# A change to a kernel

A Trainium2 kernel in raw Bass. Each change is traced through the code before it is run; then its result is given, and at the end why.

## The inputs

The reference program's inputs, by name, type and shape:

~~~text
x: float32 [3125, 128]
src: int32 [50000]
dst: int32 [50000]
edge_attr_128: float32 [50000, 128]
edge_type_6: int32 [50000]
node_type_3: int32 [3125]
L0_gnn_Wk: float32 [2, 3, 128, 128]
L0_gnn_Wq: float32 [2, 3, 128, 128]
L0_gnn_Wv: float32 [2, 3, 128, 128]
L0_gnn_Wa: float32 [2, 3, 128, 128]
L0_gnn_W_att: float32 [2, 4, 6, 32, 32]
L0_gnn_W_msg: float32 [2, 4, 6, 32, 32]
L0_gnn_pri: float32 [2, 4, 6]
L0_gnn_skip: float32 [2, 3]
L0_gnn_ln_g: float32 [2, 128]
L0_gnn_ln_b: float32 [2, 128]
L0_gnn_agg_w: float32 [2]
L0_gnn_agg_g: float32 [128]
L0_gnn_agg_b: float32 [128]
L1_gnn_Wq: float32 [128, 128]
L1_gnn_bq: float32 [128]
L1_gnn_Wk: float32 [128, 128]
L1_gnn_bk: float32 [128]
L1_gnn_Wv: float32 [128, 128]
L1_gnn_bv: float32 [128]
L1_gnn_Wo: float32 [128, 128]
L1_gnn_bo: float32 [128]
L1_gnn_Wc: float32 [128, 8]
L1_gnn_bc: float32 [8]
L1_gnn_W1: float32 [128, 512]
L1_gnn_b1: float32 [512]
L1_gnn_W2: float32 [512, 128]
L1_gnn_b2: float32 [128]
L1_gnn_g1: float32 [128]
L1_gnn_be1: float32 [128]
L1_gnn_g2: float32 [128]
L1_gnn_be2: float32 [128]
~~~

## The kernel

This version passes the check below. Parts that the changes do not touch are left out, as marked.

~~~python
import math
from contextlib import ExitStack
import numpy as np
import concourse.bass as bass
from concourse import mybir
from concourse.alu_op_type import AluOpType as ALU
F32 = mybir.dt.float32
BF16 = mybir.dt.bfloat16
I32 = mybir.dt.int32
ACT = mybir.ActivationFunctionType
X = mybir.AxisListType.X
P = 128
D = 128
# ... lines 14 to 16 left out
CH = 7
# ... lines 18 to 23 left out
STEPS = TILES + BLOCKS - 1
TAIL = -(-STEPS // CH) - CHUNKS
LAG = -(-(CH + BLOCKS - 1) // CH) - 1
GROUP = 5
GROUPS = BLOCKS // GROUP
QUAD = 4
QUADS = TILES // QUAD
QUAD_LAG = -(-(QUAD + BLOCKS - 1) // QUAD) - 1
BANKS = QUAD_LAG + 1
QUAD_LAPS = QUADS // BANKS
QUAD_TAIL = STEPS // QUAD - QUADS
# ... lines 35 to 40 stand in the diff
EPS = 1e-5
HID = 4 * D
ROWS = ["ln_g0", "ln_g1", "ln_b0", "ln_b1", "agg_g", "agg_b", "bq", "bk", "bv", "bo", "b2", "g1", "be1", "g2", "be2"]
SCAN_LEN = 2 * CH
SCANS = TILES // SCAN_LEN
SCAN_ROWS = SCANS * HEADS0
# ... lines 47 to 50 left out
ROW = 2 * D + HEADS0
# ... lines 52 to 54 left out
class Group:
    def __init__(self, block, first, end, whole):
        self.block, self.first, self.end, self.whole = block, first, end, whole
        self.lo = max(0, int(edges_below(first, -1) // P))
        self.hi = REAL - 1 if end >= NODES else min(REAL - 1, int(edges_below(end, 1) // P))
        self.tiles = self.hi - self.lo + 1
        self.rows = self.tiles * HEADS0
# ... lines 62 to 78 left out
GROUPS_OF = make_groups()
# ... lines 80 to 86 left out
        tiles = range(q * QUAD, min(q * QUAD + QUAD, REAL))
# ... lines 88 to 100 left out
def wait(eng, sem, count):
    if not isinstance(count, int) or count > 0:
        eng.wait_ge(sem, count)
# ... lines 104 to 127 left out
def path_words(nc, eng, table, c, steps, per=CH):
# ... lines 129 to 154 left out
        self.base, self.n, self.per = self.start + i * per, 0, per
# ... lines 156 to 167 left out
    def sb(self, name, shape, dt=F32):
        return self.stack.enter_context(self.nc.sbuf_tensor(f"{self.name}_{name}", shape, dt))
    def ps(self, name, shape, dt=F32):
        return self.stack.enter_context(self.nc.psum_tensor(f"{self.name}_{name}", shape, dt))
    def sem(self, name):
        self.sems.append(self.nc.alloc_semaphore(f"{self.name}_{name}"))
        return self.sems[-1]
    def block(self):
        return self.nc.Block()
def load_inputs(nc, g):
    with Phase(nc, "load") as p:
# ... lines 179 to 198 left out
        with p.block() as block:
# ... lines 200 to 204 left out
            def _(act):
# ... lines 206 to 210 left out
                nc.scalar.activation(skipe[:], skip[:], ACT.Exp, scale=-1.0).then_inc(expd, 1)
                act.wait_ge(made, 2)
                nc.scalar.activation(small[:, 4:6], small[:, 2:4], ACT.Exp, accum_out=small[:, 6:7]).then_inc(expd, 1)
# ... lines 214 to 289 left out
def count_keys(nc, g, groups, before, name):
    G = groups
# ... lines 292 to 333 left out
def count_blocks(nc, g, starts, name):
    G, CT = BLOCKS, 2 * CH
    pairs = TILES // (2 * CT)
    with Phase(nc, name) as p:
# ... lines 338 to 340 left out
        sums = p.ps("sums", [P, 512])
# ... lines 342 to 369 left out
def place_keys(nc, g, groups, before, name, records_to=None, positions=None, edge_attributes=False):
    G = groups
    CT = 2 * CH if 2 * CH * G <= 512 else CH
    pairs = TILES // (2 * CT)
    with Phase(nc, name) as p:
# ... lines 375 to 385 left out
        chain, turn = p.sem("chain"), p.sem("turn")
# ... lines 387 to 395 left out
        with p.block() as block:
# ... lines 397 to 435 left out
            if edge_attributes:
# ... lines 437 to 446 left out
                def _(act):
                    with act.Fori(0, pairs) as i:
                        for h in range(2):
                            act.wait_ge(rows_out[h], i * 32)
                            for k in range(pieces):
                                act.wait_ge(ea_used[h][k // 2], i * 2 + k % 2 + 1)
                                nc.scalar.activation(edge_row[:, h, k * piece:(k + 1) * piece], edge_sums[k][0:HEADS1, 0:piece],
                                                     ACT.Identity, bias=g.bc[:]).then_inc(ea_kept[h], 1)
                            act.wait_ge(ea_kept[h], i * pieces + pieces)
                            for q in range(2):
                                act.dma_start(g.edge_rows[q, bass.ds(i * 2 + h, 1)].rearrange("c h l -> (c h) l"),
                                              edge_row[q * HEADS0:(q + 1) * HEADS0, h, :]).then_inc(rows_out[h], 16)
                    for h in range(2):
                        act.wait_ge(rows_out[h], pairs * 32)
            if records_to is not None:
                @block.scalar
                def _(act):
                    with act.Fori(0, pairs) as i:
                        for h in range(2):
                            act.wait_ge(scattered[h], i * (16 * CT))
                            act.sem_inc(turn, 1)
                            nc.scalar.copy(rec[:, h], g.rec[:, bass.ds((i * 2 + h) * CT, CT), :]).then_inc(copied[h], 1)
# ... lines 469 to 489 left out
def path_table(nc, g, starts, table, name):
    with Phase(nc, name) as p:
        made, counted = p.sem("made"), p.sem("counted")
        B, S = BLOCKS, STEPS
# ... lines 494 to 501 left out
        small, node, tiles = p.ps("small", [P, 512]), p.ps("node", [P, 512]), p.ps("tiles", [P, 512])
# ... lines 503 to 650 left out
def typed_tables(nc, g, layer, x, name, keys_at=0):
    with Phase(nc, name) as p:
        xm = p.sb("xm", [P, TYPES, D])
        xt = p.sb("xt", [P, TYPES, D])
        kvq = p.sb("kvq", [P, 3, D])
        tab = p.sb("tab", [P, RELS, 2, D])
        pt, pk, pvq = p.ps("pt", [P, 512]), p.ps("pk", [P, 512]), p.ps("pvq", [P, 512])
        pr = [p.ps(f"pr{j}", [P, 512]) for j in range(4)]
        masked, turned, xt_ready, projected = p.sem("masked"), p.sem("turned"), p.sem("xt_ready"), p.sem("projected")
        kvq_ready, related, tab_ready = p.sem("kvq_ready"), p.sem("related"), p.sem("tab_ready")
        tab_out, chain = p.sem("tab_out"), p.sem("chain")
        rest = p.sb("rest", [P, 1, D])
        half = RELS - 4
        with p.block() as block:
            @block.vector
            def _(dve):
                v, ch = nc.vector, Chain(dve, chain)
                def mask(b):
# ... lines 669 to 687 left out
            def _(pe):
# ... lines 689 to 695 left out
                def project(b):
# ... lines 697 to 753 left out
def local_targets(nc, g, name):
    T = TILES // 4
    with Phase(nc, name) as p:
        rows = p.sb("rows", [1, 2, STEPS])
# ... lines 758 to 761 left out
        tile_b, node_b, turned, picked, count = (p.ps(n, [P, 512]) for n in ("tile_b", "node_b", "turned", "picked", "count"))
# ... lines 763 to 794 left out
def turn_edge_scores(nc, g, name, to_columns):
    J, G, R, L = SCAN_LEN, 7, SCAN_ROWS, SCAN_LEN * P
    JG = J // G
    with Phase(nc, name) as p:
        rows = p.sb("rows", [R, L])
        columns = p.sb("columns", [P, J, SCANS, HEADS0])
        bank = [p.ps(f"bank{j}", [P, 512]) for j in range(G)]
# ... lines 802 to 804 left out
        with p.block() as block:
            @block.sync
            def _(sp):
                for q in range(2):
# ... lines 809 to 811 left out
                    else:
                        sp.wait_ge(made, (q + 1) * (1 + G))
                        sp.dma_start(in_dram[q], rows[:]).then_inc(moved, 16)
# ... lines 815 to 844 left out
def sort_edge_scores(nc, g):
    copy_over(nc, g.by_edge.rearrange("(t p) w -> p t w", p=P), g.edge_sc[:], "by_edge_out")
    with Phase(nc, "by_edge_in") as p:
        idx, rows = p.sb("idx", [P, 2, CH], I32), p.sb("rows", [P, 2, CH, HEADS1])
        indexed, turn = p.sem("indexed"), p.sem("turn")
        gathered, kept = [p.sem(f"gathered{h}") for h in range(2)], [p.sem(f"kept{h}") for h in range(2)]
        with p.block() as block:
            @block.scalar
            def _(act):
                with act.Fori(0, PAIRS) as i:
                    for h in range(2):
                        act.wait_ge(gathered[h], i * (16 * CH))
                        act.sem_inc(turn, 1)
                        nc.scalar.copy(idx[:, h, :], g.number[:, bass.ds((i * 2 + h) * CH, CH)]).then_inc(indexed, 1)
# ... lines 859 to 870 left out
            def _(dve):
                with dve.Fori(0, PAIRS) as i:
                    for h in range(2):
                        dve.wait_ge(gathered[h], i * (16 * CH) + 16 * CH)
                        dve.sem_inc(turn, 1)
                        nc.vector.tensor_copy(g.edge_sc[:, bass.ds((i * 2 + h) * CH, CH), :], rows[:, h]).then_inc(kept[h], 1)
# ... lines 877 to 900 left out
        for k, (_, _, node, slot) in enumerate(words):
# ... lines 902 to 908 left out
def gather_scores(nc, g, heads, with_values, tab, idx, near, name):
    H = heads
    W = 2 * D if with_values else D
    with Phase(nc, name) as p:
# ... lines 913 to 922 left out
        per = 16 * QUAD
# ... lines 924 to 926 left out
        with p.block() as block:
            @block.scalar
            def _(act):
                def quad(i, j, parity):
                    n = i * BANKS + j
                    ones.keep(act, multiplied, n, parity).then_inc(ones.copied, 1)
                    if not in_tail(i):
                        wait(act, gathered[j], i * per)
                        act.sem_inc(turn, 1)
                        nc.scalar.copy(cur[:, j, :], idx[:, bass.ds(n * QUAD, QUAD)]).then_inc(indexed, 1)
# ... lines 937 to 1007 left out
def segment_bounds(nc, g, name):
    H, J, G, R = HEADS0, SCAN_LEN, 7, SCAN_ROWS
    JG, L = J // G, J * P
    with Phase(nc, name) as p:
        seg = p.sb("seg", [R, L])
        columns = p.sb("columns", [P, J, SCANS, H])
        bank = [p.ps(f"bank{j}", [P, 512]) for j in range(G)]
# ... lines 1015 to 1043 left out
def segment_softmax(nc, g, group, name, scale=None):
    H = HEADS0
    J = SCAN_LEN
    G = 7
    JG = J // G
    L = J * P
    R = SCAN_ROWS
    with Phase(nc, name) as p:
# ... lines 1052 to 1061 left out
        bank = [p.ps(f"bank{j}", [P, 512]) for j in range(G)]
# ... lines 1063 to 1070 left out
        with p.block() as block:
# ... lines 1072 to 1076 left out
            def _(dve):
                v, ch = nc.vector, Chain(dve, made)
                if scale is not None:
                    v.tensor_scalar(by_scan[:], heads, scale, None, ALU.mult).then_inc(dve_note, 1)
# ... lines 1081 to 1160 left out
            def _(act):
# ... lines 1162 to 1166 left out
                nc.scalar.activation(seg[:], a[:], ACT.Exp).then_inc(act_done, 1)
# ... lines 1168 to 1172 left out
def aggregate(nc, g, table, name, weighted):
    width = D if weighted else MSG
    with Phase(nc, name) as p:
# ... lines 1176 to 1180 left out
        sums = p.ps("sums", [P, 7 * 512])
        blocks_of_sums = sums[:, 0:BLOCKS * D].rearrange("p (b d) -> p b d", d=D)
        landed = [p.sem(f"landed{j}") for j in range(RING)]
        cleared, zeroed, ready, marked, stepped = (p.sem(n) for n in ("cleared", "zeroed", "ready", "marked", "stepped"))
# ... lines 1185 to 1191 left out
        with p.block() as block:
# ... lines 1193 to 1224 left out
            else:
                @block.gpsimd
                def _(pool):
                    def weigh(i, j, steps):
                        pool.wait_ge(landed[j], i * 16 + 16)
                        rows = ring[:, j].rearrange("p t (h d) -> p t h d", h=HEADS0)
                        w = g.score[:, bass.ds((i * RING + j) * CH, CH), 0:HEADS0]
                        nc.gpsimd.tensor_tensor(rows, rows, spread(w, 3, D // HEADS0), ALU.mult)\
                            .then_inc(ready, 1)
                    laps(pool, weigh, tail=False, peel=False)
            @block.vector
            def _(dve):
# ... lines 1237 to 1240 left out
                def mark(i, j, steps):
# ... lines 1242 to 1249 left out
                    for k, (_, slot, node, _) in enumerate(path_words(nc, dve, table, c, steps)):
                        if k < VECTOR_STEPS:
                            ins = v.tensor_scalar(oh[:, h, k, :], flat(blocks[:, bass.ds(node, 1), :]),
# ... lines 1253 to 1260 left out
                v.tensor_copy(g.agg[:], blocks_of_sums).then_inc(kept, 1)
                dve.wait_ge(kept, 1)
            @block.tensor
            def _(pe):
                pe.wait_ge(cleared, 1)
                for j in range(7):
                    nc.tensor.matmul(sums[:, j * 512:(j + 1) * 512], zeros[:, 0:P], zeros[:], start=True, stop=True).then_inc(zeroed, 1)
                def chunk(i, j, steps):
                    c, h = i * RING + j, j % slots_of_ones
                    pe.wait_ge(marked, c + 1)
                    if weighted and not in_tail(i):
                        pe.wait_ge(ready, c + 1)
                    pe.sem_inc(turn, 1)
                    for k, (_, slot, node, _) in enumerate(path_words(nc, pe, table, c, steps)):
                        mm = nc.tensor.matmul(flat(blocks_of_sums[:, bass.ds(node, 1), :]), oh[:, h, k, :],
                                              flat(slots[:, bass.ds(slot, 1), 0:D]), start=False, stop=True, skip_group_check=True)
                    mm.then_inc(stepped, 1)
                laps(pe, chunk)
def make_plan(tables):
# ... lines 1280 to 1286 stand in the diff
            put(u + d, stage, k)
        soften = u + 5
        w = max(u + 4, weigh)
        for i in range(len(grp.parts())):
            put(w + i, "weigh", k, i)
# ... lines 1292 to 1304 stand in the diff
    for _i in range(len(_g.parts())):
        PART_AT[_k, _i] = len(PART_AT)
PARTS_TO = [PART_AT[k, len(g.parts()) - 1] + 1 for k, g in enumerate(GROUPS_OF)]
QUAD_PARTS = [max(PART_AT[k, i] + 1 for k, g in enumerate(GROUPS_OF) for i, (q, _, _) in enumerate(g.parts()) if q == Q)
              for Q in range(QUADS)]
BLOCK_PARTS = [max(PARTS_TO[k] for k, g in enumerate(GROUPS_OF) if g.block == b) for b in range(BLOCKS)]
SPLIT = [k for k, g in enumerate(GROUPS_OF) if not g.whole]
OH_RING = 74
HOTS = 3
WAYS = 32 + HEADS0
def make_oh_ring():
    at, old, pos = [], [], 0
    held = []
    for q, (_, n) in enumerate(QUAD_STEPS):
# ... lines 1319 to 1327 left out
def check_plan(plan):
    slot = {s: u for u, stages in plan.items() for s in stages}
# ... lines 1330 to 1342 left out
        def sb(name, shape, dt=F32):
            return stack.enter_context(nc.sbuf_tensor(f"win_{name}", shape, dt))
        n = len(GROUPS_OF)
        self.near = sb("near", [P, NEAR], BF16)
        self.mask = sb("mask", [P, n, P + 1], BF16)
        self.all = sb("all", [WAYS, n, MOST], BF16)
        self.only = sb("only", [P, len(SPLIT), P], BF16)
# ... lines 1350 to 1352 left out
def prepare_windows(nc, g, w):
    BANKS_OF = 4
    with Phase(nc, "windows") as p:
        steps, base = p.sb("steps", [P, NEAR], I32), p.sb("base", [P, NEAR])
        before, after = p.sb("before", [P, TILES], I32), p.sb("after", [P, TILES], I32)
# ... lines 1358 to 1363 left out
        bank = [p.ps(f"bank{h}", [P, 512]) for h in range(BANKS_OF)]
# ... lines 1365 to 1371 left out
        def keep(copy, k, done):
# ... lines 1373 to 1376 left out
            copy(w.mask[0:R, k, P:P + 1], b[0:R, 2 * P - 1:2 * P]).then_inc(done, 1)
        with p.block() as block:
# ... lines 1379 to 1429 left out
            def _(pe):
# ... lines 1431 to 1435 left out
                for k, grp in enumerate(GROUPS_OF):
# ... lines 1437 to 1439 left out
                    for a in range(2):
                        mm = t_.transpose(b[0:R, a * P:(a + 1) * P], spreads[:, a, at].rearrange("p t h -> p (t h)"), g.ident[:])
                    if k in SPLIT:
                        mm = t_.transpose(b[0:R, 2 * P:3 * P], limits[:, SPLIT.index(k), 0:grp.tiles].rearrange("p t h -> p (t h)"),
                                          g.ident[:])
                    mm.then_inc(turned, 1)
def stream_layer(nc, g, w, layer, x, y, tab_in, tab_out):
    tables = tab_out is not None
    plan = make_plan(tables)
# ... lines 1449 to 1451 left out
    with Phase(nc, f"stream{layer}") as p:
# ... lines 1453 to 1456 left out
        score = p.sb("score", [P, TILES, HEADS0])
# ... lines 1458 to 1462 left out
        carry = p.sb("carry", [P, 2])
        car = p.sb("car", [WAYS, MOST + 1])
        den = p.sb("den", [P, 2, HEADS0])
        agg, aggt = p.sb("agg", [P, D]), p.sb("aggt", [P, D])
# ... lines 1467 to 1475 stand in the diff
        turned_oh = p.ps("turned_oh", [P, WIDEST * P], BF16)
        sums = [p.ps(f"sums{h}", [P, 512]) for h in range(2)]
        soft = p.ps("soft", [P, 512])
        node_a, node_b = p.ps("node_a", [P, 512]), p.ps("node_b", [P, 512])
# ... lines 1480 to 1482 left out
        turned_s, ended, picked, carried, returned, lowered, raised, turned_p, kept_p, weighed, heated, added = (
            p.sem(n) for n in ("turned_s", "ended", "picked", "carried", "returned", "lowered", "raised", "turned_p", "kept_p",
                               "weighed", "heated", "added"))
        divided, turned_a, kept_a, rested, mixed, updated, spread_out, rooted, normed = (
# ... lines 1487 to 1493 stand in the diff
        kept_to = [0]
        for grp in GROUPS_OF:
            kept_to.append(kept_to[-1] + len(ring_runs(grp)))
        with p.block() as block:
# ... lines 1498 to 1507 left out
            def _(pe):
# ... lines 1509 to 1525 left out
                def stage(name, k, i=0):
                    if name in ("scores", "ends", "back", "probs"):
                        grp = GROUPS_OF[k]
                        R, T = grp.rows, grp.tiles
                    if name == "scores":
                        pe.wait_ge(summed, grp.hi // QUAD + 1)
                        wait(pe, lowered, k)
                        wait(pe, kept_p, kept_to[k])
                        t_.transpose(soft[0:R, 0:P], score[:, grp.lo:grp.hi + 1, :].rearrange("p t h -> p (t h)"), g.ident[:])\
                            .then_inc(turned_s, 1)
                    elif name == "ends":
# ... lines 1537 to 1540 left out
                    elif name == "back":
# ... lines 1542 to 1546 left out
                    elif name == "probs":
                        pe.wait_ge(raised, k + 1)
                        t_.transpose(soft[:, 2 * P:2 * P + R], expo[0:R, :], g.ident[0:R, 0:R]).then_inc(turned_p, 1)
                    elif name == "sum":
                        q, t0, t1 = GROUPS_OF[k].parts()[i]
                        n, b = PART_AT[k, i], GROUPS_OF[k].block
# ... lines 1553 to 1559 stand in the diff
                            mm = t_.matmul(sums[b % 2][:, 0:D + HEADS0], hot[:, n % HOTS, t - t0, :], ring[:, at_ring(t), D:ROW],
                                           start=(first and t == GROUPS_OF[k].lo), stop=(final and t == GROUPS_OF[k].hi))
# ... lines 1562 to 1579 stand in the diff
                            for t in range(TYPES):
                                wt = g.typed(a, layer + 1, t)
# ... lines 1582 to 1599 stand in the diff
                turn(0)
                for q in range(QUADS + 1):
                    for j in range(4):
                        if q < QUADS and j < len(tiles_of(q)):
                            if j == 0:
# ... lines 1605 to 1613 left out
            def _(dve):
                v, ch = nc.vector, Chain(dve, chain)
# ... lines 1616 to 1630 left out
                def reduce(q):
                    n = len(tiles_of(q))
                    dve.wait_ge(scored, q + 1)
                    v.tensor_reduce(score[:, q * QUAD:q * QUAD + n, :],
                                    prod[:, q % 2, 0:n].rearrange("p t (h d) -> p t h d", h=HEADS0), X, ALU.add).then_inc(summed, 1)
# ... lines 1636 to 1641 left out
                def stage(name, k, i=0):
                    if name in ("scores", "ends", "back"):
                        grp = GROUPS_OF[k]
# ... lines 1645 to 1657 left out
                    elif name == "back":
                        dve.wait_ge(returned, k + 1)
                        for a, one in enumerate((tile_of, tile_of[:, ::-1])):
# ... lines 1661 to 1670 left out
                    elif name == "weigh":
                        q, t0, t1 = GROUPS_OF[k].parts()[i]
                        at = slice(at_ring(t0), at_ring(t0) + t1 - t0 + 1)
                        dve.wait_ge(kept_p, kept_to[k + 1])
                        rows = lambda a: ring[:, at, a * D:(a + 1) * D].rearrange("p t (h d) -> p t h d", h=HEADS0)
                        v.tensor_tensor(rows(1), rows(0), spread(ring[:, at, 2 * D:ROW], 3, D // HEADS0), ALU.mult).then_inc(weighed, 1)
                    elif name == "divide":
                        dve.wait_ge(added, BLOCK_PARTS[k])
                        ch(v.tensor_scalar(den[:, 0], sums[k % 2][:, D:D + HEADS0], 0.5, None, ALU.max))
                        ch(v.reciprocal(den[:, 1], den[:, 0]))
                        wait(dve, turned_a, k)
                        v.tensor_tensor(agg[:].rearrange("p (h d) -> p h d", h=HEADS0),
                                        sums[k % 2][:, 0:D].rearrange("p (h d) -> p h d", h=HEADS0),
                                        spread(den[:, 1], 2, D // HEADS0), ALU.mult).then_inc(divided, 1)
                    elif name == "update":
# ... lines 1686 to 1692 stand in the diff
                            else:
                                to.then_inc(updated, 1)
                                dve.wait_ge(updated, k + 1)
                        ch(v.bn_stats(parts[:], new[:]))
                        wait(dve, rooted, k)
                        v.bn_aggr(mv[:], parts[:]).then_inc(spread_out, 1)
                    elif name == "normalise":
                        dve.wait_ge(rooted, k + 1)
                        ch(v.reciprocal(std[:, 1:2], std[:, 0:1]))
                        ch(v.scalar_tensor_tensor(shifted_new[:], new[:], mv[:, 0:1], g.row(f"ln_g{layer}"), ALU.subtract, ALU.mult))
                        v.scalar_tensor_tensor(y[:, k, :], shifted_new[:], std[:, 1:2], g.row(f"ln_b{layer}"), ALU.mult, ALU.add)\
                            .then_inc(normed, 1)
                    elif name == "project":
                        dve.wait_ge(kept_kvq, k + 1)
                        part = lambda a: g.q_parts[:, k:k + 1, a, :]
                        q = kvq[:, 2:3, :]
                        ch(v.tensor_scalar(part(0), q, 1.0, None, ALU.mult))
                        ch(v.tensor_tensor(left[:], q, part(0), ALU.subtract))
                        ch(v.tensor_scalar(part(1), left[:], 1.0, None, ALU.mult))
                        v.tensor_tensor(part(2), left[:], part(1), ALU.subtract).then_inc(parted, 1)
                def side(u):
                    for s in plan.get(u, ()):
# ... lines 1715 to 1723 stand in the diff
                    side(4 * q)
                    if q:
                        multiply(q - 1)
                    side(4 * q + 1)
                    if q:
# ... lines 1729 to 1735 left out
                dve.wait_ge(normed, BLOCKS)
                if tables:
                    dve.wait_ge(parted, BLOCKS)
            @block.scalar
            def _(act):
                s = nc.scalar
                def keep_turned(q):
# ... lines 1743 to 1745 left out
                    s.copy(oht[:, q % 2, 0:n * P], turned_oh[:, 0:n * P]).then_inc(copied, 1)
                def stage(name, k, i=0):
                    if name == "back":
                        R = GROUPS_OF[k].rows
                        act.wait_ge(lowered, k + 1)
                        wait(act, turned_p, k)
                        s.activation(expo[0:R], fw[0:R], ACT.Exp).then_inc(raised, 1)
                    elif name == "probs":
# ... lines 1754 to 1756 left out
                        for t0, t1 in ring_runs(GROUPS_OF[k]):
                            c = 2 * P + (t0 - GROUPS_OF[k].lo) * HEADS0
                            n = t1 - t0 + 1
                            s.copy(ring[:, at_ring(t0):at_ring(t0) + n, 2 * D:ROW],
                                   soft[:, c:c + n * HEADS0].rearrange("p (t h) -> p t h", h=HEADS0)).then_inc(kept_p, 1)
                    elif name == "weigh":
# ... lines 1763 to 1765 left out
                        act.wait_ge(marked, q + 1)
                        wait(act, added, n - HOTS + 1)
                        s.copy(hot[:, n % HOTS, 0:t1 - t0 + 1, :], oh[:, first:first + t1 - t0 + 1, :]).then_inc(heated, 1)
                    elif name == "turn_sums":
                        wait(act, updated, k)
# ... lines 1771 to 1810 stand in the diff
                    side(4 * q)
                    if q + 1 < QUADS:
                        keep_turned(q + 1)
                    for j in range(1, 4):
# ... lines 1815 to 1817 left out
            if tables:
                @block.sync
                def _(sp):
                    for b in range(BLOCKS):
                        sp.wait_ge(tab_ready, 4 * b + 4)
                        sp.dma_start(tab_out.rearrange("(n r) w -> n (r w)", r=RELS)[b * P:(b + 1) * P, :],
                                     tab[:].rearrange("p r a d -> p (r a d)")).then_inc(tab_sent, 16)
                    sp.wait_ge(tab_sent, BLOCKS * 16)
def typed_update(nc, g, layer, x, y):
    with Phase(nc, f"upd{layer}") as p:
        xm = p.sb("xm", [P, TYPES, GROUP, D])
        xt = p.sb("xt", [P, GROUP, TYPES, D])
# ... lines 1830 to 1832 left out
        masked, turned, xt_ready, projected = p.sem("masked"), p.sem("turned"), p.sem("xt_ready"), p.sem("projected")
        chain, updated = p.sem("chain"), p.sem("updated")
        with p.block() as block:
            @block.vector
            def _(dve):
                v, ch = nc.vector, Chain(dve, chain)
                ch(v.tensor_scalar(keep[:], g.gate[:, layer, :], -1.0, 2.0, ALU.mult, ALU.add))
                def mask(n):
                    wait(dve, turned, n)
                    for t in range(TYPES):
                        v.tensor_tensor(xm[:, t], g.agg[:, bass.ds(n * GROUP, GROUP), :],
                                        spread(g.mask[:, t, bass.ds(n * GROUP, GROUP)], 2, D), ALU.mult).then_inc(masked, 1)
                def update(n):
                    at = bass.ds(n * GROUP, GROUP)
                    wait(dve, updated, n)
# ... lines 1848 to 1851 left out
                    v.tensor_tensor(y[:, at, :], gated[:], rest[:], ALU.add).then_inc(updated, 1)
# ... lines 1853 to 1860 left out
            def _(pe):
                t_ = nc.tensor
                def turn_rows(n):
                    wait(pe, xt_ready, n)
                    pe.wait_ge(masked, n * TYPES + TYPES)
# ... lines 1866 to 1869 left out
                def project(n):
                    wait(pe, updated, n)
# ... lines 1872 to 1882 left out
            def _(act):
                with act.Fori(0, GROUPS) as n:
                    act.wait_ge(projected, n)
                    act.wait_ge(turned, n + 1)
                    nc.scalar.copy(xt[:].rearrange("p b t d -> p (b t d)"), pt[:, 0:GROUP * TYPES * D]).then_inc(xt_ready, 1)
def plain_tables(nc, g, x):
    with Phase(nc, "tab2") as p:
        xs, xt = p.sb("xs", [P, GROUP, D]), p.sb("xt", [P, GROUP, D])
# ... lines 1891 to 1894 left out
        qkv_ready, out, chain = p.sem("qkv_ready"), p.sem("out"), p.sem("chain")
        bias = g.rows[:, ROWS.index("bq") * D:(ROWS.index("bq") + 3) * D]
        with p.block() as block:
# ... lines 1898 to 1919 left out
            def _(pe):
# ... lines 1921 to 1926 left out
                def project(n):
# ... lines 1928 to 1938 left out
            def _(act):
                with act.Fori(0, GROUPS) as n:
                    act.wait_ge(projected, n)
                    act.wait_ge(turned, n + 1)
                    nc.scalar.copy(flat(xt[:]), pt[:, 0:GROUP * D]).then_inc(xt_ready, 1)
# ... lines 1944 to 1950 left out
def scatter_messages(nc, g):
    with Phase(nc, "msg") as p:
# ... lines 1953 to 1959 left out
        per = 16 * QUAD
# ... lines 1961 to 1963 left out
        with p.block() as block:
# ... lines 1965 to 2005 left out
            def _(act):
                act.wait_ge(cleared, 2)
                def quad(i, j, parity):
# ... lines 2009 to 2015 left out
                    nc.scalar.copy(ring[:, slot, :, D], g.src[:, bass.ds(m * QUAD, QUAD)]).then_inc(named, 1)
                    nc.scalar.copy(idx[:, slot, :], g.pos[:, bass.ds(m * QUAD, QUAD)]).then_inc(named, 1)
# ... lines 2018 to 2032 left out
def output_projection(nc, g, x, y):
    with Phase(nc, "proj") as p:
        xs, xt = p.sb("xs", [P, GROUP, D]), p.sb("xt", [P, GROUP, D])
        pt, ph = p.ps("pt", [P, 1024]), p.ps("ph", [P, 1024])
        copied, turned, xt_ready, projected, updated = (p.sem(n) for n in ("copied", "turned", "xt_ready", "projected", "updated"))
        made = p.sem("made")
        with p.block() as block:
            @block.vector
            def _(dve):
                with dve.Fori(0, GROUPS) as n:
                    at = bass.ds(n * GROUP, GROUP)
                    dve.wait_ge(turned, n)
                    nc.vector.tensor_scalar(xs[:], g.agg[:, at, :], 1.0, None, ALU.mult).then_inc(copied, 1)
                    dve.wait_ge(projected, n + 1)
                    nc.vector.tensor_tensor(y[:, at, :], ph[:, 0:GROUP * D].rearrange("p (b d) -> p b d", d=D),
                                            x[:, at, :], ALU.add).then_inc(updated, 1)
                dve.wait_ge(updated, GROUPS)
# ... lines 2050 to 2052 left out
            def _(pe):
                with pe.Fori(0, GROUPS) as n:
# ... lines 2055 to 2059 left out
                    pe.wait_ge(updated, n)
# ... lines 2061 to 2065 left out
            def _(act):
                with act.Fori(0, GROUPS) as n:
                    act.wait_ge(projected, n)
                    act.wait_ge(turned, n + 1)
                    nc.scalar.copy(flat(xt[:]), pt[:, 0:GROUP * D]).then_inc(xt_ready, 1)
def feed_forward(nc, g, xn, x2, x1, y, out):
    with Phase(nc, "ffn") as p:
        xs, xt = p.sb("xs", [P, GROUP, D]), p.sb("xt", [P, GROUP, D])
        hid = p.sb("hid", [P, GROUP, 4, P])
        pt, p1 = p.ps("pt", [P, 1024]), p.ps("p1", [P, GROUP, 4, P])
        copied, turned, xt_ready, opened, hid_ready, closed, updated = (
            p.sem(n) for n in ("copied", "turned", "xt_ready", "opened", "hid_ready", "closed", "updated"))
        made, stored = p.sem("made"), p.sem("stored")
        width = GROUP * P
        with p.block() as block:
            @block.vector
            def _(dve):
# ... lines 2083 to 2086 left out
                def add(n):
                    dve.wait_ge(closed, n + 1)
                    nc.vector.tensor_tensor(y[:, bass.ds(n * GROUP, GROUP), :],
                                            pt[:, 0:width].rearrange("p (b d) -> p b d", d=D),
                                            x2[:, bass.ds(n * GROUP, GROUP), :], ALU.add).then_inc(updated, 1)
# ... lines 2092 to 2097 left out
            def _(pe):
                t_ = nc.tensor
                with pe.Fori(0, GROUPS) as n:
                    pe.wait_ge(updated, n)
# ... lines 2102 to 2118 left out
            def _(act):
                with act.Fori(0, GROUPS) as n:
                    act.wait_ge(opened, n * GROUP)
                    act.wait_ge(turned, n + 1)
                    nc.scalar.copy(flat(xt[:]), pt[:, 0:width]).then_inc(xt_ready, 1)
# ... lines 2124 to 2130 left out
            def _(sp):
                sp.wait_ge(updated, GROUPS)
                sp.dma_start(out, flat(y[:])).then_inc(stored, 16)
                sp.wait_ge(stored, 16)
class Graph:
    def __init__(self, nc, stack, ins):
        self.ins = ins
        def sb(name, shape, dt=F32):
            return stack.enter_context(nc.sbuf_tensor(name, shape, dt))
        self.ident, self.tri = sb("ident", [P, P]), sb("tri", [P, P])
# ... lines 2141 to 2151 left out
        self.rows = sb("rows", [P, len(ROWS) * D])
        self.mask, self.gate = sb("mask", [P, TYPES, BLOCKS]), sb("gate", [P, LAYERS, BLOCKS])
# ... lines 2154 to 2166 left out
        self.rel_tab, self.q_tab = dram("rel_tab", [NP * RELS, 2 * D]), dram("q_tab", [NP, D])
        self.next_tab = dram("next_tab", [NP * RELS, 2 * D])
        self.edge_rows = dram("edge_rows", [2, SCANS, HEADS0, SCAN_LEN * P])
# ... lines 2170 to 2172 left out
        def sb(name, shape, dt=F32):
            return stack.enter_context(nc.sbuf_tensor(name, shape, dt))
# ... lines 2175 to 2178 left out
    def sorted_buffers(self, nc, stack, name):
        def sb(n, shape, dt=F32):
            return stack.enter_context(nc.sbuf_tensor(f"{name}_{n}", shape, dt))
# ... lines 2182 to 2185 left out
        self.agg = sb("agg", [P, BLOCKS, D])
        self.score = sb("score", [P, TILES, HEADS1])
    def row(self, name):
        at = ROWS.index(name)
        return self.rows[:, at * D:(at + 1) * D]
    def typed3(self, which, layer):
        at = (which * LAYERS + layer) * TYPES
        return self.wtyped[:, at * D:(at + TYPES) * D]
# ... lines 2194 to 2199 stand in the diff
def path_phases(nc, g, name):
    digits(nc, g, 1, f"{name}_block", shift=7)
    with nc.sbuf_tensor(f"{name}_starts", [1, BLOCKS], F32) as starts:
        count_blocks(nc, g, starts[:], f"{name}_count")
        path_table(nc, g, starts[:], g.tab_dst, f"{name}_path")
    local_targets(nc, g, f"{name}_near")
    segment_bounds(nc, g, f"{name}_bounds")
def sort_records(nc, g):
    with nc.sbuf_tensor("before", [P, 1 + LO * TILES], F32) as before:
# ... lines 2209 to 2216 left out
def any_layers(nc, g):
    with ExitStack() as stack:
# ... lines 2219 to 2221 left out
        for l in range(LAYERS):
            typed_tables(nc, g, l, x, name=f"any_tab{l}")
            gather_scores(nc, g, HEADS0, True, g.rel_tab, g.rel_idx, g.q_parts, f"scores{l}")
            segment_softmax(nc, g, 0, f"softmax{l}")
            aggregate(nc, g, g.tab_dst, f"agg{l}", True)
# ... lines 2227 to 2237 left out
def build_program(nc, ins, out):
    with ExitStack() as stack:
        g = Graph(nc, stack, ins)
        if True:
            with nc.sbuf_tensor("dst_rows_sb", [P, TILES + 1], I32) as g.dst_rows, nc.sbuf_tensor("range", [P, 2, TILES], F32) as g.range:
# ... lines 2243 to 2248 left out
            with nc.If(unordered > 0):
                nc.all_engine_barrier()
                with nc.sbuf_tensor("any_keys", [P, TILES], F32) as g.keys:
# ... lines 2252 to 2261 left out
            with nc.sbuf_tensor("src_keys", [P, TILES], F32) as g.keys, nc.sbuf_tensor("before_blocks", [P, 1 + BLOCKS * TILES], F32) as before:
# ... lines 2263 to 2265 left out
                with nc.sbuf_tensor("tab_src_sb", [1, 4 * STEPS], I32) as tab:
# ... lines 2267 to 2269 left out
        with nc.If(unordered > 0):
            with nc.sbuf_tensor("edge_sc", [P, TILES, HEADS1], F32) as g.edge_sc:
# ... lines 2272 to 2278 left out
        with nc.sbuf_tensor("keys_again", [P, TILES], F32) as g.keys:
# ... lines 2280 to 2291 left out
        with nc.sbuf_tensor("v_parts", [P, BLOCKS, 3, D], BF16) as g.v_parts:
# ... lines 2293 to 2297 left out
        with nc.sbuf_tensor("tab_src_in", [1, 4 * STEPS], I32) as tab:
# ... lines 2299 to 2310 left out
    for a, at in enumerate((0, WAYS - h)):
# ... lines 2312 to 2325 left out
def lay_out(inp):
# ... lines 2327 to 2340 left out
    tiles = [t for t, _ in STEP_LIST]
# ... lines 2342 to 2353 left out
    for which, name in enumerate(("L0_gnn_W_att", "L0_gnn_W_msg")):
# ... lines 2355 to 2362 left out
    rows = dict(ln_g0=a["L0_gnn_ln_g"][0], ln_g1=a["L0_gnn_ln_g"][1], ln_b0=a["L0_gnn_ln_b"][0],
                ln_b1=a["L0_gnn_ln_b"][1], agg_g=a["L0_gnn_agg_g"], agg_b=a["L0_gnn_agg_b"])
    for n in ("bq", "bk", "bv", "bo", "b2", "g1", "be1", "g2", "be2"):
        rows[n] = a["L1_gnn_" + n]
# ... lines 2367 to 2382 left out
~~~

## The check

Each version is built for the chip and then run in the instruction-level simulator with its race detector on. The run must end, and the outputs must be finite and agree with the reference within bounds. A version can fail by a data race, a semaphore race, a deadlock, NaN or inf, wrong values, a read of memory that it has not written, or a refusal by the build. The simulator fills memory that was never written with NaN and refuses most reads of bytes that still belong to an earlier tile.

## Change 1, to the kernel above

~~~diff
--- before.py
+++ after.py
@@ -35,6 +35,7 @@
 REC = 4
 TYPES, RELS, LAYERS = 3, 6, 2
 HEADS0, HEADS1 = 4, 8
+DH0 = D // HEADS0
 MSG = 132
 LO, HI = 64, NP // 64
 BIG = 1.0e30
@@ -1280,7 +1281,7 @@
     at = {}
     def put(u, *stage):
         at.setdefault(u, []).append(stage)
-    soften = weigh = node = 0
+    soften = weigh = summing = tables_at = 0
     for k, grp in enumerate(GROUPS_OF):
         u = max(4 * (grp.hi // QUAD + 1) + 2, soften, weigh - 3)
         for d, stage in enumerate(("scores", "ends", "back", "probs")):
@@ -1292,13 +1293,15 @@
             put(w + i + 1, "sum", k, i)
         weigh = w + len(grp.parts())
         if k + 1 == len(GROUPS_OF) or GROUPS_OF[k + 1].block != grp.block:
-            n = max(weigh + 1, node)
-            stages = ["divide", "turn_sums", "update", "normalise"]
+            n = max(weigh + 1, summing)
+            for d, stage in enumerate(("divide", "turn_sums", "update", "normalise")):
+                put(n + d, stage, grp.block)
+            summing = n + 4
             if tables:
-                stages += ["turn_nodes", "project", "relate0", "relate1", "relate2"]
-            for d, stage in enumerate(stages):
-                put(n + d, stage, grp.block)
-            node = n + len(stages)
+                n = max(n + 4, tables_at)
+                for d, stage in enumerate(("turn_nodes", "project", "relate0", "relate1")):
+                    put(n + d, stage, grp.block)
+                tables_at = n + 4
     return at
 PART_AT = {}
 for _k, _g in enumerate(GROUPS_OF):
@@ -1467,9 +1470,9 @@
         keep, share = p.sb("keep", [P, BLOCKS]), p.sb("share", [P, TYPES, BLOCKS])
         rest, new, shifted_new = p.sb("rest", [P, D]), p.sb("new", [P, D]), p.sb("shifted_new", [P, D])
         parts, mv, std = p.sb("parts", [P, 6]), p.sb("mv", [P, 2]), p.sb("std", [P, 2])
-        eps = p.sb("eps", [P, 1])
+        eps, warm = p.sb("eps", [P, 1]), p.sb("warm", [P, 2])
         if tables:
-            xm, xt, kvq = p.sb("xm", [P, TYPES, D]), p.sb("xt", [P, TYPES, D]), p.sb("kvq", [P, 3, D])
+            picker, xt, kvq = p.sb("picker", [P, TYPES, P]), p.sb("xt", [P, TYPES, D]), p.sb("kvq", [P, 3, D])
             tab = p.sb("tab", [P, RELS, 2, D])
             left = p.sb("left", [P, 1, D])
         near_rows = [p.ps(f"near_rows{h}", [P, QUAD, P]) for h in range(2)]
@@ -1487,7 +1490,7 @@
             p.sem(n) for n in ("divided", "turned_a", "kept_a", "rested", "mixed", "updated", "spread_out", "rooted", "normed"))
         masked, turned_x, kept_x, projected, kept_kvq, related, tab_ready, tab_sent = (
             p.sem(n) for n in ("masked", "turned_x", "kept_x", "projected", "kept_kvq", "related", "tab_ready", "tab_sent"))
-        chain, ready, parted = p.sem("chain"), p.sem("ready"), p.sem("parted")
+        chain, ready, parted, halved = p.sem("chain"), p.sem("ready"), p.sem("parted"), p.sem("halved")
         tiles_of = lambda q: range(q * QUAD, min(q * QUAD + QUAD, REAL))
         filled = lambda q: (q // SLOTS) * 16 * QUAD + 16 * len(tiles_of(q))
         at_ring = lambda t: t % (SLOTS * QUAD)
@@ -1553,7 +1556,7 @@
                         first = k == 0 or GROUPS_OF[k - 1].block != b
                         final = k + 1 == K or GROUPS_OF[k + 1].block != b
                         if first and i == 0:
-                            wait(pe, divided, b - 1)
+                            wait(pe, updated, b - 1)
                         pe.wait_ge(weighed, n + 1)
                         pe.wait_ge(heated, n + 1)
                         for t in range(t0, t1 + 1):
@@ -1562,18 +1565,18 @@
                         mm.then_inc(added, 1)
                     elif name == "turn_sums":
                         pe.wait_ge(divided, k + 1)
-                        if tables:
-                            wait(pe, tab_ready, 4 * k)
-                        t_.transpose(node_a[:, 0:D], agg[:], g.ident[:]).then_inc(turned_a, 1)
+                        t_.transpose(sums[k % 2][:, 2 * D:3 * D], agg[:], g.ident[:]).then_inc(turned_a, 1)
                     elif name == "update":
                         pe.wait_ge(kept_a, k + 1)
-                        wait(pe, updated, k)
-                        t_.matmul(node_b[:, 0:TYPES * D], aggt[:], g.typed3(3, layer), start=True, stop=True).then_inc(mixed, 1)
+                        t_.matmul(sums[k % 2][:, 0:2 * D], aggt[:], g.typed3(3, layer)[:, 0:2 * D], start=True, stop=True)
+                        t_.matmul(sums[k % 2][:, 3 * D:4 * D], aggt[:], g.typed3(3, layer)[:, 2 * D:3 * D], start=True, stop=True)\
+                            .then_inc(mixed, 1)
                     elif name == "turn_nodes":
+                        pe.wait_ge(normed, k + 1)
                         pe.wait_ge(masked, TYPES * k + TYPES)
-                        for t in range(TYPES):
-                            mm = t_.transpose(node_a[:, t * D:(t + 1) * D], xm[:, t, :], g.ident[:])
-                        mm.then_inc(turned_x, 1)
+                        wait(pe, tab_ready, 4 * k)
+                        t_.matmul(node_a[:, 0:TYPES * D], y[:, k, :], picker[:].rearrange("p t n -> p (t n)"), start=True, stop=True)\
+                            .then_inc(turned_x, 1)
                     elif name == "project":
                         pe.wait_ge(kept_x, k + 1)
                         for a in range(3):
@@ -1582,18 +1585,20 @@
                                 lhs, rhs = (wt, xt[:, t, :]) if a < 2 else (xt[:, t, :], wt)
                                 mm = t_.matmul(node_b[:, a * D:(a + 1) * D], lhs, rhs, start=(t == 0), stop=(t == TYPES - 1))
                         mm.then_inc(projected, 1)
-                    elif name == "relate0":
+                    elif name in ("relate0", "relate1"):
+                        a = int(name == "relate1")
                         pe.wait_ge(kept_kvq, k + 1)
-                        t_.matmul(node_a[:, 0:4 * D], kvq[:, 0, :], g.relation(0, layer + 1)[:, 0:4 * D], start=True, stop=True)\
-                            .then_inc(related, 1)
-                    elif name == "relate1":
-                        t_.matmul(node_b[:, 0:2 * D], kvq[:, 0, :], g.relation(0, layer + 1)[:, 4 * D:6 * D], start=True, stop=True)
-                        t_.matmul(node_b[:, 2 * D:4 * D], kvq[:, 1, :], g.relation(1, layer + 1)[:, 0:2 * D], start=True, stop=True)\
-                            .then_inc(related, 1)
-                    elif name == "relate2":
-                        pe.wait_ge(tab_ready, 4 * k + 1)
-                        t_.matmul(node_a[:, 0:4 * D], kvq[:, 1, :], g.relation(1, layer + 1)[:, 2 * D:6 * D], start=True, stop=True)\
-                            .then_inc(related, 1)
+                        if a:
+                            pe.wait_ge(tab_ready, 4 * k + 2)
+                        for h in range(HEADS0):
+                            rows = slice(h * DH0, (h + 1) * DH0)
+                            if h == 2:
+                                pe.wait_ge(halved, 4 * k + 2 * a + 2)
+                            mm = t_.matmul((node_a, node_b)[h % 2][:, h // 2 * RELS * DH0:(h // 2 + 1) * RELS * DH0], kvq[rows, a, :],
+                                           g.head_relations(a, layer + 1, h), start=True, stop=True)
+                            if h < 2:
+                                mm.then_inc(halved, 1)
+                        mm.then_inc(related, 1)
                 def side(u):
                     for s in plan.get(u, ()):
                         stage(*s)
@@ -1686,7 +1691,8 @@
                         dve.wait_ge(mixed, k + 1)
                         dve.wait_ge(rested, k + 1)
                         for t in range(TYPES):
-                            to = v.scalar_tensor_tensor(new[:], node_b[:, t * D:(t + 1) * D], share[:, t, k:k + 1],
+                            at = (0, D, 3 * D)[t]
+                            to = v.scalar_tensor_tensor(new[:], sums[k % 2][:, at:at + D], share[:, t, k:k + 1],
                                                         rest[:] if t == 0 else new[:], ALU.mult, ALU.add)
                             if t < TYPES - 1:
                                 ch(to)
@@ -1715,9 +1721,10 @@
                         stage(*s)
                 v.memset(car[:, 0:1], -BIG).then_inc(ready, 1)
                 v.memset(eps[:], EPS).then_inc(ready, 1)
+                v.memset(warm[:], 0.0).then_inc(ready, 1)
                 ch(v.tensor_scalar(keep[:], g.gate[:, layer, :], -1.0, 2.0, ALU.mult, ALU.add))
                 ch(v.tensor_tensor(share[:], g.mask[:], spread(g.gate[:, layer, :], 1, TYPES), ALU.mult))
-                dve.wait_ge(ready, 2)
+                dve.wait_ge(ready, 3)
                 mark(0)
                 mark(1)
                 for q in range(QUADS + 1):
@@ -1771,40 +1778,37 @@
                         s.activation(rest[:], x[:, k, :], ACT.Identity, scale=keep[:, k:k + 1]).then_inc(rested, 1)
                         act.wait_ge(turned_a, k + 1)
                         wait(act, mixed, k)
-                        s.copy(aggt[:], node_a[:, 0:D]).then_inc(kept_a, 1)
+                        s.copy(aggt[:], sums[k % 2][:, 2 * D:3 * D]).then_inc(kept_a, 1)
+                        if tables:
+                            wait(act, turned_x, k)
+                            for t in range(TYPES):
+                                s.activation(picker[:, t, :], g.ident[:], ACT.Identity, scale=g.mask[:, t, k:k + 1]).then_inc(masked, 1)
                     elif name == "update":
                         act.wait_ge(spread_out, k + 1)
                         wait(act, normed, k)
                         s.activation(std[:, 0:1], mv[:, 1:2], ACT.Sqrt, bias=eps[:]).then_inc(rooted, 1)
-                    elif name == "normalise" and tables:
-                        act.wait_ge(normed, k + 1)
-                        wait(act, turned_x, k)
-                        for t in range(TYPES):
-                            s.activation(xm[:, t, :], y[:, k, :], ACT.Identity, scale=g.mask[:, t, k:k + 1]).then_inc(masked, 1)
+                        s.activation(warm[:, 1:2], warm[:, 0:1], ACT.Exp)
                     elif name == "turn_nodes":
                         act.wait_ge(turned_x, k + 1)
                         wait(act, projected, k)
                         s.copy(xt[:].rearrange("p t d -> p (t d)"), node_a[:, 0:TYPES * D]).then_inc(kept_x, 1)
                     elif name == "project":
                         act.wait_ge(projected, k + 1)
-                        wait(act, related, 3 * k)
+                        wait(act, related, 2 * k)
                         wait(act, parted, k)
                         s.copy(kvq[:].rearrange("p a d -> p (a d)"), node_b[:, 0:3 * D]).then_inc(kept_kvq, 1)
-                    elif name == "relate0":
-                        act.wait_ge(related, 3 * k + 1)
-                        wait(act, tab_sent, 16 * k)
-                        s.copy(tab[:, 0:4, 1, :], node_a[:].rearrange("p (r d) -> p r d", d=D)).then_inc(tab_ready, 1)
-                    elif name == "relate1":
-                        act.wait_ge(related, 3 * k + 2)
-                        s.copy(tab[:, 4:6, 1, :], node_b[:, 0:2 * D].rearrange("p (r d) -> p r d", d=D)).then_inc(tab_ready, 1)
-                        s.copy(tab[:, 0:2, 0, :], node_b[:, 2 * D:4 * D].rearrange("p (r d) -> p r d", d=D)).then_inc(tab_ready, 1)
-                    elif name == "relate2":
-                        act.wait_ge(related, 3 * k + 3)
-                        s.copy(tab[:, 2:6, 0, :], node_a[:].rearrange("p (r d) -> p r d", d=D)).then_inc(tab_ready, 1)
+                    elif name in ("relate0", "relate1"):
+                        a = int(name == "relate1")
+                        act.wait_ge(related, 2 * k + a + 1)
+                        if not a:
+                            wait(act, tab_sent, 16 * k)
+                        for j, bank in enumerate((node_a, node_b)):
+                            s.copy(tab[:, :, 1 - a, :].rearrange("p r (i j d) -> p j i r d", j=2, d=DH0)[:, j],
+                                   bank[:, 0:2 * RELS * DH0].rearrange("p (i r d) -> p i r d", i=2, d=DH0)).then_inc(tab_ready, 1)
                 def side(u):
                     for a in plan.get(u, ()):
                         stage(*a)
-                act.wait_ge(ready, 2)
+                act.wait_ge(ready, 3)
                 act.wait_ge(chain, 2)
                 keep_turned(0)
                 for q in range(QUADS + 1):
@@ -2194,6 +2198,9 @@
     def typed(self, which, layer, t):
         at = (which * LAYERS + layer) * TYPES + t
         return self.wtyped[:, at * D:(at + 1) * D]
+    def head_relations(self, which, layer, h):
+        rows = slice(h * DH0, (h + 1) * DH0)
+        return self.relation(which, layer).rearrange("p (r d) -> p r d", d=D)[rows, :, rows]
     def relation(self, which, layer):
         at = (2 * layer + which) * RELS
         return self.wrel[:, at * D:(at + RELS) * D]
~~~

### Trace

1. The hunks, in order.
 - `DH0` = 128/4 = 32.
 - `make_plan`: the node stages stay at n..n+3. With tables, `turn_nodes`, `project`, `relate0`, `relate1` get a second cursor, and `relate2` is gone.
 - Buffers: `warm` [P,2] is new, and `picker` [P,3,128] replaces `xm` [P,3,128].
 - Semaphore `halved` is new.
 - PE `sum` waits on `updated` instead of `divided`.
 - PE `turn_sums` and `update` move from `node_a`/`node_b` to `sums[k % 2]`.
 - PE `turn_nodes` becomes one matmul with `picker`.
 - PE `relate*` becomes four K=32 matmuls per stage.
 - DVE `update` reads `sums`. `warm` gets a memset, and `ready` reaches 3.
 - ACT: the `aggt` source moves, `picker` is built in `turn_sums`, an Exp on `warm` is added, and the `tab` copies change shape.
 - `head_relations` is new.

2. Plan arithmetic. Let S_k be the slot of `divide` and T_k that of `turn_nodes`. S_k >= S_{k-1}+4 because `summing = n + 4`. T_0 = S_0+4, and T_k = max(S_k+4, T_{k-1}+4) = S_k+4 by induction. So stages sit at S: divide, turn_sums, update, normalise, turn_nodes, project, relate0, relate1 = S+0..S+7. Block k can overlap block k-1 at S_k = S_{k-1}+4. Shared slots then hold (turn_nodes k-1, divide k), (project, turn_sums), (relate0, update), (relate1, normalise), with the older block's stage put first on every engine.

3. Layout of `sums[k % 2]` (512 fp32 columns). Accumulation uses 0:132, the turned aggregate 256:384, and the mixed results 0:256 and 384:512. The PE transpose waits `divided, k + 1`, after both DVE reads of 0:132. PE `update` waits `kept_a, k + 1`, so ACT has finished 256:384 before the bank is written again. The second matmul's `start=True` clears bits of the whole bank. Does that spoil the first one's result? The Trainium skill's PSUM page says bits are cleared and not data, and nothing accumulates afterwards. DVE reads offsets (0, 128, 384) for types 0, 1, 2, which match the weights' split 0:256 and 256:384. `mixed` sits on the second matmul, and matmuls complete in program order.

4. Reuse of the bank by block b. The previous tenant is b-2, whose last reader is the third DVE op, which increments `updated` to b-1. PE waits exactly `updated, b - 1`. For b=0 and 1 the count is <= 0 and no wait is emitted; for b=2 it is 1. The removed `wait(pe, updated, k)` in `update` guarded `node_b`, no longer used there; in `turn_sums` the removed `tab_ready` wait guarded `node_a`, also gone from it. Both are replaced by this one wait.

5. Can that wait deadlock? PE `sum` of block b must come after PE `update` of b-2 at S_{b-2}+2. With W = `weigh` after block b-2, S is W+1 when not held by its cursor, so update is at W+3. If block b-1 had one group of one part directly after, the first sum of b could stand at W+2, ahead of it. That needs tiny blocks: u is also bounded by 4*(hi//4+1)+2, four slots per quad. A rise of `hi` by at least 8 from one block's last group to the next lifts that bound by eight slots or more. The previous plan took nine slots per block with tables. The sizes are in omitted lines, and so is most of `check_plan`. BLOCKS*D must fit the 3584 columns of `aggregate`, so there are at most 28 blocks. No printed line forces the bad case; this stays a small open risk.

6. `picker`. ACT writes `ident * mask[:, t, k]` in slot S_k+1 after `wait(act, turned_x, k)`. The reader of k-1, PE `turn_nodes`, sits at S_{k-1}+4 <= S_k, so it is issued in an earlier slot. For k=0 there is no wait. Three increments give `masked` 3k+3, what PE waits for. Matmul: out[d, t*128+n] = sum_m y[m,k,d]*ident[m,n]*mask[m,t] = y[n,d]*mask[n,t], the same thing the three transposes gave. N=384 fits a bank. `y` is ordered by `normed, k + 1`. `node_a` is free by `tab_ready, 4 * k`. The old ACT `normalise` stage, removed, took its `normed` wait with it; that wait now stands on PE.

7. `project` writes `node_b` 0:384. Its last readers are the copies of block k-1, covered by the `tab_ready` wait PE already passed in `turn_nodes`. ACT copies to `kvq` after `related, 2 * k`. `related` rises once in each of two stages, so 2k is all of block k-1. DVE's reads are covered by `parted, k`.

8. Relate matmuls, a=0, k=0. h=0 goes to `node_a` 0:192, h=1 to `node_b` 0:192, h=2 to `node_a` 192:384, h=3 to `node_b` 192:384. Heads 0 and 2 are different row tiles in one bank. The skill's PSUM page warns that these may not overlap. Is there a wait? `halved` is 2 after h=0 and h=1, and h=2 waits 4*0+0+2 = 2. For a=1 it waits 4 and for k=1 6 and 8, each matching the running total. h=3 follows the same wait, so h=1 is finished. h=2 and h=3 use different banks. `related` is only on h=3: the TensorE page says concurrent row-tile matmuls complete in pc order, so the increment covers h=2.

9. Reuse between a=0 and a=1. ACT's two copies lift `tab_ready` to 4k+2, and PE waits for it before h=0 of a=1. After a=1 it is 4k+4, which SP waits for. ACT waits `related` 2k+1 and 2k+2. `tab_sent, 16 * k` precedes the first write of `tab` for a block; the a=1 copies follow in the same engine's order. In the overlapping slots, PE relate0(k-1) depends only on older ACT work, so no cycle forms.

10. Operands. `kvq[rows, a, :]` is [32,128] and the relation slice is [32,6,32], both from partition 32h. The TensorE page allows 0/32/64/96. The moving operand is three-dimensional while the output is a flat 192 columns; the counts agree at 6*32 = 192, in order r, d. Whether the builder wants equal ranks or infers a tile at 96 is not shown, a residual refusal risk.

11. Values. For output column i*64+j*32+d, head h = 2i+j. Bank j holds heads with h % 2 == j, at i*192 + r*32 + d. The target view `p j i r d` at `[:, j]` is [p, i, r, d], equal to the source view. a=0 writes half 1 and a=1 half 0, as before. Restricting to diagonal blocks needs `wrel` to be block diagonal by head. The layout code is omitted; the per-head names and HEADS0 = 4 are consistent with it, and nothing printed contradicts it.

12. `warm`. DVE memsets both columns, `ready` reaches 3, and ACT waits 3 before any stage. DVE's own wait is 3 too. The Exp reads column 0 and writes column 1 with no increment. Do repeated writes race? Between two of them ACT passes `spread_out, k + 2`, which depends on `kept_a` from a later ACT copy in the strict FIFO. The last one, in the layer without tables, has no waiter before the phase's memory is reused. The block's end can order it. The all-engine barrier is described as drain plus wait; the Trainium skill says a drain waits for an idle engine. Whether `Block` ends in that barrier is not printed, so this closes with a remainder. SBUF grows by eight bytes of data.

13. Weighing. Each moved bank has a wait that reaches its last reader, the counts 4k+2, 2k and 3k+3 agree with their increments, and the layout algebra reproduces the old table. The riskiest new access is the h=2 matmul into `node_a` beside h=0 from another row tile, closed by `pe.wait_ge(halved, 4 * k + 2 * a + 2)`. The remaining doubts, in order, are the unsignalled last Exp, the shape or tile rules of the builder, and the plan with small blocks. The forecast is a pass.

Verdict before the run: it passes the check (chance of passing: 77 in 100).

### Result

The version passed the check. It also gave the right result on a Trainium2 chip.

## Why change 1 passed

A near version failed with a data race:

~~~text
PsumBankConflict: PSUM bank conflict (core 0): PE WRITE(stream0_node_a) and the earlier PE WRITE(stream0_node_a) both use PSUM bank 6, partitions 0-31, and nothing orders them: the earlier instruction is PE instruction #1061 and engine PE is only synchronized with PE instructions through #1056. PSUM collision: two Tensor Engine matmuls from different row tiles (stationary operands at SBUF partitions 0 and 64, tiling mode 32x128) write the same PSUM bank quadrant (partitions 0-127 and 0-127) without ordering. The PE array runs different row tiles of one tiling mode concurrently; on trn2 this is NRT error 1004 (PSUM_COLLISION) at 4 or more fp32 columns per matmul and silently wrong sums at 1-2 [cut]
~~~

From that version to this one:

~~~diff
--- before.py
+++ after.py
@@ -1491,5 +1491,5 @@
         masked, turned_x, kept_x, projected, kept_kvq, related, tab_ready, tab_sent = (
             p.sem(n) for n in ("masked", "turned_x", "kept_x", "projected", "kept_kvq", "related", "tab_ready", "tab_sent"))
-        chain, ready, parted = p.sem("chain"), p.sem("ready"), p.sem("parted")
+        chain, ready, parted, halved = p.sem("chain"), p.sem("ready"), p.sem("parted"), p.sem("halved")
         tiles_of = lambda q: range(q * QUAD, min(q * QUAD + QUAD, REAL))
         filled = lambda q: (q // SLOTS) * 16 * QUAD + 16 * len(tiles_of(q))
@@ -1593,6 +1593,10 @@
                         for h in range(HEADS0):
                             rows = slice(h * DH0, (h + 1) * DH0)
+                            if h == 2:
+                                pe.wait_ge(halved, 4 * k + 2 * a + 2)
                             mm = t_.matmul((node_a, node_b)[h % 2][:, h // 2 * RELS * DH0:(h // 2 + 1) * RELS * DH0], kvq[rows, a, :],
                                            g.head_relations(a, layer + 1, h), start=True, stop=True)
+                            if h < 2:
+                                mm.then_inc(halved, 1)
                         mm.then_inc(related, 1)
                 def side(u):
~~~

The easiest place to break is inside one `relate` stage. The four head matmuls read `kvq[rows, a, :]` from partitions 0, 32, 64 and 96. Heads 0 and 2 both write `node_a`, at columns 0:192 and 192:384, and heads 1 and 3 share `node_b` in the same way. Different columns do not help. The PSUM page says different row tiles may not access one bank at the same time, and the message calls this a collision.

`pe.wait_ge(halved, 4 * k + 2 * a + 2)` before head 2 holds it back until heads 0 and 1 have both finished. Each stage adds two to `halved`, so the waits for k=0 are 2 and 4, and for k=1 they are 6 and 8.

The near version lacks only `halved`, that wait and `mm.then_inc(halved, 1)`. Its message names two writes of `stream0_node_a` with stationary operands at partitions 0 and 64, which are heads 0 and 2. It says PE is synchronized only through #1056, while the earlier write is #1061. The same wait also covers heads 1 and 3. Between stages, `pe.wait_ge(tab_ready, 4 * k + 2)` does this job.

The trace in hindsight. The forecast was right, and step 8 decided it, with the cause that the near run confirms.
Step 5 is false in "the first sum of b could stand at W+2, ahead of it". Block b-1 has u >= W-3, so `soften = u + 5` is at least W+2. Then block b has w >= W+6 and its first sum stands at W+7 or later, after the update at W+3. The doubt about tiny blocks closes in the printed plan.
Steps 10, 11 and 12 left doubts on lines not printed: operand shapes and tiles, the layout of `wrel`, and the end of `Block`. The pass settles all three for this build and these inputs in the simulator. The chip run gave the right result.

To carry over. When a full-height matmul is split into row slices of one tiling mode that share a PSUM bank quadrant, check that a wait or an explicit drain holds each matmul from a different row tile until the earlier one in that bank quadrant has completed, even where their columns are disjoint.
